# A change to a kernel

A Trainium2 kernel in raw Bass for eight cores. Each change is traced through the code before it is run; then its result is given, and at the end why.

## The inputs

From the reference program:

~~~python
kernel_name = 'mk_xattn_seq_d4_seqx_r4_e7bea6'
~~~

The reference program's inputs, by name, type and shape, before any split over the cores:

~~~text
x: float32 [8, 112, 256]
ctx_1024: float32 [8, 375, 256]
L0_xattn_sa_wq: float32 [256, 256]
L0_xattn_sa_bq: float32 [256]
L0_xattn_sa_wk: float32 [256, 256]
L0_xattn_sa_bk: float32 [256]
L0_xattn_sa_wv: float32 [256, 256]
L0_xattn_sa_bv: float32 [256]
L0_xattn_sa_wo: float32 [256, 256]
L0_xattn_sa_bo: float32 [256]
L0_xattn_ca_wq: float32 [256, 256]
L0_xattn_ca_bq: float32 [256]
L0_xattn_ca_wk: float32 [256, 256]
L0_xattn_ca_bk: float32 [256]
L0_xattn_ca_wv: float32 [256, 256]
L0_xattn_ca_bv: float32 [256]
L0_xattn_ca_wo: float32 [256, 256]
L0_xattn_ca_bo: float32 [256]
L0_xattn_ln1_g: float32 [256]
L0_xattn_ln1_b: float32 [256]
L0_xattn_ln2_g: float32 [256]
L0_xattn_ln2_b: float32 [256]
L0_xattn_ln3_g: float32 [256]
L0_xattn_ln3_b: float32 [256]
L0_xattn_router_w: float32 [256, 8]
L0_xattn_router_b: float32 [8]
L0_xattn_e_w1: float32 [8, 256, 1024]
L0_xattn_e_b1: float32 [8, 1024]
L0_xattn_e_w2: float32 [8, 1024, 256]
L0_xattn_e_b2: float32 [8, 256]
L1_xattn_ln1_g: float32 [256]
L1_xattn_ln1_b: float32 [256]
L1_xattn_ln2_g: float32 [256]
L1_xattn_ln2_b: float32 [256]
L1_xattn_ln3_g: float32 [256]
L1_xattn_ln3_b: float32 [256]
L1_xattn_a1_wq: float32 [256, 256]
L1_xattn_a1_wk: float32 [256, 256]
L1_xattn_a1_wv: float32 [256, 256]
L1_xattn_a1_wo: float32 [256, 256]
L1_xattn_a1_bo: float32 [256]
L1_xattn_a2_wq: float32 [256, 256]
L1_xattn_a2_wk: float32 [256, 256]
L1_xattn_a2_wv: float32 [256, 256]
L1_xattn_a2_wo: float32 [256, 256]
L1_xattn_a2_bo: float32 [256]
L1_xattn_ff_w1: float32 [256, 2048]
L1_xattn_ff_b1: float32 [2048]
L1_xattn_ff_w2: float32 [1024, 256]
L1_xattn_ff_b2: float32 [256]
L1_xattn_d_q1: float32 [1]
L1_xattn_d_k1: float32 [1]
L1_xattn_d_v1: float32 [1]
L1_xattn_d_w1: float32 [1]
L1_xattn_d_q2: float32 [1]
L1_xattn_d_k2: float32 [1]
L1_xattn_d_v2: float32 [1]
L1_xattn_d_w2: float32 [1]
L2_xattn_ln_g: float32 [256]
L2_xattn_ln_b: float32 [256]
L2_xattn_wq: float32 [256, 1024]
L2_xattn_bq: float32 [1024]
L2_xattn_wkv: float32 [256, 2048]
L2_xattn_bkv: float32 [2048]
L2_xattn_wo: float32 [1024, 256]
L2_xattn_bo: float32 [256]
L3_xattn_ln1_g: float32 [256]
L3_xattn_ln1_b: float32 [256]
L3_xattn_attn_qkv_w: float32 [768, 256]
L3_xattn_attn_qkv_b: float32 [768]
L3_xattn_attn_proj_w: float32 [256, 256]
L3_xattn_attn_proj_b: float32 [256]
L3_xattn_ln2_g: float32 [256]
L3_xattn_ln2_b: float32 [256]
L3_xattn_q_w: float32 [256, 256]
L3_xattn_q_b: float32 [256]
L3_xattn_k_w: float32 [256, 256]
L3_xattn_k_b: float32 [256]
L3_xattn_v_w: float32 [256, 256]
L3_xattn_v_b: float32 [256]
L3_xattn_ca_proj_w: float32 [256, 256]
L3_xattn_ca_proj_b: float32 [256]
L3_xattn_ln3_g: float32 [256]
L3_xattn_ln3_b: float32 [256]
L3_xattn_fc_w: float32 [1024, 256]
L3_xattn_fc_b: float32 [1024]
L3_xattn_proj_w: float32 [256, 1024]
L3_xattn_proj_b: float32 [256]
~~~

## The kernel

This version passes the check below. Parts that the changes do not touch are left out, as marked.

~~~python
from contextlib import ExitStack
import concourse.bass as bass
from concourse import mybir
F32 = mybir.dt.float32
BF16 = mybir.dt.bfloat16
F16 = mybir.dt.float16
U32 = mybir.dt.uint32
ALU = mybir.AluOpType
ACT = mybir.ActivationFunctionType
AX = mybir.AxisListType
NCORES = 8
T, D, M = 112, 256, 375
H = 16
HD, HD2 = D // H, 64
HT = 8
KT = D // 128
C, MC = 3, M // 3
E, FF = 8, 1024
FT = FF // 128
NG, GM = 2, FT // 2
MAGIC = 1.5 * 2.0 ** 23
EPS = 1e-5
NRING = 4
NP = 5
NT = 3
SLOTS = 4
HOME = [0, 1, 2, 3, "ff", "attn", 0, 1]
SLOT = KT * FF + FT * D
COLS = {}
# ... lines 30 to 44 left out
NCOL = sum(n for _, n in COLS.values())
ROWS = {name: i for i, name in enumerate([
# ... lines 47 to 49 left out
NROW = len(ROWS)
WEIGHTS = {
# ... lines 52 to 62 left out
    def __init__(self, name, kind, pre=None, res=None, quant=None, causal=False, cross=False, replace=False, **w):
        self.name, self.kind, self.pre, self.res = name, kind, pre, res
        self.quant, self.causal, self.cross, self.replace, self.w = quant, causal, cross, replace, w
        self.wide = kind == "wide"
        self.hd = HD2 if self.wide else HD
        self.per = 1 if cross else 4
        self.slots = H // self.per
        self.keys = M if cross else T
        self.chunk, self.chunks = (MC, C) if cross else (T, 1)
        self.halves = 2
# ... lines 73 to 78 left out
ROUTE = Layer("route", "route", pre=("L0_xattn_ln2_g", "L0_xattn_ln2_b"), replace=True)
L0LN = Layer("L0ln", "norm", pre=("L0_xattn_ln3_g", "L0_xattn_ln3_b"))
# ... lines 81 to 93 left out
L3CA = Layer("L3ca", "attn", pre=("L3_xattn_ln2_g", "L3_xattn_ln2_b"), res="L3_xattn_ca_proj_b", cross=True,
             q=("L3_xattn_q_w", 0), k=("L3_xattn_k_w", 0), v=("L3_xattn_v_w", 0), o=("L3_xattn_ca_proj_w", 0),
             bq=("L3_xattn_q_b", 0), bk=("L3_xattn_k_b", 0), bv=("L3_xattn_v_b", 0))
L3FF = Layer("L3ff", "gelu", pre=("L3_xattn_ln3_g", "L3_xattn_ln3_b"), res="L3_xattn_proj_b",
             w1=("L3_xattn_fc_w", 0), w2=("L3_xattn_proj_w", 0), b1=("L3_xattn_fc_b", 0))
LAYERS = [L0SA, L0CA, ROUTE, L0LN, L1A1, L1A2, L1FF, L2AT, L3SA, L3CA, L3FF]
BEFORE = {L.name: LAYERS[i - 1] for i, L in enumerate(LAYERS) if i}
SELF_ORDER = {
    "plain": "k0 q0 k1 s0 mx0 q1 s1 mx1 ex0 ex1 v s2 mx2 ve tp0 s3 mx3 rs0 te0 ex2 | tp1 av0 te1 ex3 | tp2 av1 te2 fin0 rs1 |"
             " tp3 av2 te3 tro0 | av3 |",
    "wide": "q0 q1 s0 mx0 q2 s1 mx1 ex0 q3 ex1 s2 mx2 tp0 s3 mx3 rs0 te0 ex2 | tp1 av0 te1 ex3 | tp2 av1 te2 fin0 rs1 |"
            " tp3 av2 te3 tro0 | av3 wh |",
    "quant": "k0 q0 v s0 mx0 s1 mx1 ve ex0 k1 q1 rc0 ex1 s2 mx2 sp0 rc1 s3 mx3 tp0 ex2 sp1 te0 | ex3 rc2 tp1 av0 sp2 te1 |"
             " rc3 tp2 av1 sp3 te2 fin0 | tp3 av2 te3 tro0 | av3 |",
}
def attention_steps(L, gap=(), after=(), fill=()):
    fill = list(fill)
# ... lines 111 to 131 left out
    else:
        for part in SELF_ORDER["wide" if L.wide else "quant" if L.quant else "plain"].split("|"):
            for word in part.split():
                kind = word.rstrip("0123456789")
                out.append((kind, L) + ((int(word[len(kind):]),) if len(kind) < len(word) else ()))
            out += fill.pop(0) if fill else []
    return out + [x for f in fill for x in f] + [("fin", L, 1), ("tro", L, 1)] + ([] if L.cross or L.wide else [("wh", L)]) + [("wo", L)]
def hidden_steps(L, gap=(), after=(), fill=()):
    fill = list(fill)
    out = [("ln", L)] + list(gap) + [("trx", L, 0), ("trx", L, 1), ("xb", L)] + list(after)
    for m in range(FT + 2):
        if m < FT:
            out += [("fg", L, m), ("fa", L, m)] if L.kind == "geglu" else [("fa", L, m)]
        if m >= 2:
            out.append(("f2", L, m - 2))
        if fill:
            out += fill.pop(0)
    return out + [("fx", L)]
def expert_steps(fill):
    out, groups = [], [(e, g) for e in range(E) for g in range(NG)]
    for i in range(len(groups) + 1):
# ... lines 153 to 163 left out
def context(L):
    keys = [[("kc", L, mt), ("kce", L, mt)] for mt in range(KT)]
    values = [[("vc", L, c), ("vce", L, c)] for c in range(C)]
    return keys, values
# ... lines 168 to 190 left out
RING = {"trx", "ctr", "q", "k", "v", "kc", "vc", "k2", "v2", "s", "tro", "wo", "fg", "fa", "eh", "bt", "rt1", "rt2", "rt3"}
EMPTIED_BY = {"v": "ve", "kc": "kce", "vc": "vce", "k2": "k2e", "v2": "v2e", "s": "ex"}
class Plan:
    def __init__(self):
        self.steps = network_steps()
        self.ring = self.order(lambda k, L: k in RING)
        self.slot = self.order(lambda k, L: k == "s")
        self.norm = self.order(lambda k, L: k in ("ln", "cl"))
        self.normed = self.order(lambda k, L: k == "ln")
        self.xb = self.order(lambda k, L: k == "xb")
        self.part = self.order(lambda k, L: k == "v2e" or k in ("ve", "kce", "vce") and not L.quant or k == "q" and L.cross and not L.quant)
        self.int = self.order(lambda k, L: k in ("q", "k", "ve", "kce", "vce") and bool(L.quant))
        self.raw_mask = self.order(lambda k, L: k == "k" and bool(L.quant))
        self.masked_q = self.order(lambda k, L: k == "qm")
        self.summed = self.order(lambda k, L: k == "rc")
        self.quant_max = self.order(lambda k, L: k == "mx" and bool(L.quant))
# ... lines 207 to 209 left out
                by = ("dve", "act") if not st[1].cross else ("act",)
                for eng in by:
                    counts[eng] += 1
                self.scaled[st[1].name, st[2]] = {eng: counts[eng] for eng in by}
        self.tp_act = self.order(lambda k, L: k == "te" and not L.quant)
        self.fin = self.order(lambda k, L: k == "fin")
        self.inverse = self.order(lambda k, L: k == "rs")
        self.y = self.order(lambda k, L: k in ("ew", "fx"))
        self.gate = self.order(lambda k, L: k == "fg")
    def order(self, wanted):
        out = {}
        for st in self.steps:
            if wanted(st[0], st[1]):
                out[self.key(st)] = len(out)
        return out
    @staticmethod
    def key(st):
        return (st[0], st[1].name if st[1] else "moe") + st[2:]
D_NAMES = ["L1_xattn_d_q1", "L1_xattn_d_k1", "L1_xattn_d_v1", "L1_xattn_d_w1",
           "L1_xattn_d_q2", "L1_xattn_d_k2", "L1_xattn_d_v2", "L1_xattn_d_w2"]
def network(nc, t, out):
    plan = Plan()
    steps, key_of = plan.steps, plan.key
    with ExitStack() as ctx:
        def sb(name, shape, dt=F32):
            return ctx.enter_context(nc.sbuf_tensor(name, shape, dt))
        def sem(name):
            return ctx.enter_context(nc.semaphore(name))
        def bank(name, dt=F32):
            return ctx.enter_context(nc.psum_tensor(name, [128, 512 if dt == F32 else 1024], dt))
        ident, ident16, identh = sb("ident", [128, 128]), sb("ident16", [128, 128], BF16), sb("identh", [128, 128], F16)
# ... lines 241 to 251 left out
        def col(name, i=0, n=1):
            return cols[:, COLS[name][0] + i:COLS[name][0] + i + n]
        def row(name):
            return rows[:, ROWS[name], :]
# ... lines 256 to 262 left out
        def span(buf, at, k, n):
            return buf[:, at:at + k * n].rearrange("p (k n) -> p k n", k=k)
# ... lines 265 to 277 left out
        LATE = [(2, L1_ATTN), (3, ["L2_xattn_wkv"]), ("ff", ["L1_xattn_ff_w1", "L1_xattn_ff_w2"]),
# ... lines 279 to 284 left out
                k, n = WEIGHTS[name][0] // 128, WEIGHTS[name][1]
                weight[name] = span(buf, at, k, n)
                at += k * n
        w_in = {name: sem("in_" + name) for name in weight}
        expert_in = [sem(f"expert_in{e}") for e in range(E)]
        x, xb, xn = sb("x", [T, D]), sb("xb", [T, D]), sb("xn", [T, D])
        hT = sb("hT", [128, KT, T])
        cT, ctok, cnT = sb("cT", [128, KT, M]), sb("ctok", [T, D]), sb("cnT", [128, KT, T])
        stats, mv, nrm = sb("stats", [T, 2, 6]), sb("mv", [T, 2, 2]), sb("nrm", [T, 2, 2])
        qT = sb("qT", [128, 8, T])
        qS = sb("q_split", [128, KT, 2, T], F16)
        qI = sb("q_int", [128, KT, T], BF16)
        raw = sb("raw", [128, 2, M])
# ... lines 298 to 307 left out
        P = sb("P", [128, NP, 4 * T])
        w2_low = sb("w2_low", [128, FT * D], F16)
        PT = sb("P_turned", [128, NT, 2 * 4 * T + 16], F16)
        PTI = PT[:].bitcast(BF16)
# ... lines 312 to 314 left out
        OT = sb("OT", [128, 8, T])
        hid = sb("hid", [128, 2, FT, T])
# ... lines 317 to 329 left out
        ring = [bank(f"ring{i}") for i in range(NRING)]
        TP = [bank(f"turned{i}") for i in range(2)]
        O = [bank(f"attn_out{i}") for i in range(2)]
        Y = O
        s = {n: sem(n) for n in [
            "ident_in", "cols_in", "half_in", "x_in", "ctx_in", "ctok_in", "rows_in", "route_in", "tables_done", "rows_done", "pad_done",
            "ring_full", "xb_done", "pool_chain", "dve_chain", "act_chain", "stat_done", "rstd_done", "xn_done", "ctok_normed",
            "part_done", "clipped", "int_done", "int_act", "q_masked", "max_done", "rq_done", "rc_done", "whole_max", "scaled_dve",
            "scaled_act", "tp_done", "tp_hi", "turned", "av_done",
            "inverse_done", "fin_done", "y_full", "y_free", "hid_split", "w2_high", "w2_split", "b1_high", "b1_split", "gate_full", "rt_max", "rt_exp", "rt_gap", "rt_w", "comb_done", "stored"]}
        ring_free = [sem(f"ring_free{i}") for i in range(NRING)]
        def ring_bank(key):
            return ring[plan.ring[key] % NRING]
        def ring_mark(key):
            return ring_free[plan.ring[key] % NRING]
        def wait_full(eng, key):
            eng.wait_ge(s["ring_full"], plan.ring[key] + 1)
        def wait_emptied(eng, key):
            u = plan.ring[key]
            eng.wait_ge(ring_free[u % NRING], u // NRING + 1)
        def wait_bank(eng, key):
            u = plan.ring[key]
            if u >= NRING:
                eng.wait_ge(ring_free[u % NRING], u // NRING)
        def wait_x(eng, L):
            if L is L0SA:
                eng.wait_ge(s["x_in"], 16)
            elif L is L0LN:
                eng.wait_ge(s["y_free"], plan.y["ew", "moe", E - 1] + 1)
            else:
                B = BEFORE[L.name]
                if B is L0LN:
                    eng.wait_ge(s["xn_done"], plan.normed["ln", B.name] + 1)
                elif "o" in B.w:
                    wait_emptied(eng, ("wo", B.name))
                else:
                    eng.wait_ge(s["y_free"], plan.y["fx", B.name] + 1)
        def wait_hT(eng, L, kind="trx"):
            for kt in range(KT):
                wait_emptied(eng, (kind, L.name, kt))
        def wait_weight(eng, w):
            eng.wait_ge(w_in[w[0]], 16)
        def wait_turned(eng, j):
            eng.wait_ge(s["turned"], j + 1)
        def wait_scaled(eng, L, n):
            for by, count in plan.scaled[L.name, n].items():
                eng.wait_ge(s["scaled_" + by], count)
        def wtile(w, kt, c0, n):
            return weight[w[0]][:, kt, w[1] + c0:w[1] + c0 + n]
        def parity(L):
            return LAYERS.index(L) % 2
        by_slot = {j: k for k, j in plan.slot.items()}
        def slot_before(j, back):
            return by_slot[j - back]
        layer_of = {L.name: L for L in LAYERS}
        def inv_delta(L, which):
            i = 4 * (L.quant - 1) + "qkvw".index(which)
            return dinv[:, i:i + 1]
        def raw_slot(key):
            return plan.int[key] % 2
        def wait_raw(eng, key):
            eng.wait_ge(s["int_done"], plan.int[key] - 1)
            done = sum(before[0] == "k" and v < plan.int[key] - 1 for before, v in plan.int.items())
            if done:
                eng.wait_ge(s["int_act"], done)
        def quant_source(st):
            kind, L = st[0], st[1]
            ringkey = ({"ve": "v", "kce": "kc", "vce": "vc"}.get(kind, kind), L.name) + st[2:]
            p, n = {"q": (128, T), "k": (128, T), "ve": (T, D), "kce": (128, M), "vce": (MC, D)}[kind]
            return ringkey, p, n, kind[0]
        def scores_in(L, n):
            return L.per * L.keys
        def load(sp, name):
            sp.dma_start(weight[name], t[name].rearrange("(k p) n -> p k n", p=128)).then_inc(w_in[name], 16)
        def load_expert(sp, e):
            for name, place in zip(("L0_xattn_e_w1", "L0_xattn_e_w2"), expert[e]):
                sp.dma_start(place, t[name][e].rearrange("(k p) n -> p k n", p=128)).then_inc(expert_in[e], 16)
        with nc.Block() as block:
            @block.sync
            def _(sp):
# ... lines 410 to 426 left out
                load(sp, "L0_xattn_router_w")
                sp.dma_start(ctok[:], t["ctx_1024"][0:T, :]).then_inc(s["ctok_in"], 16)
                sp.dma_start(iota[:], t["iota"]).then_inc(s["route_in"], 16)
                sp.dma_start(rb_row[:], t["L0_xattn_router_b"].rearrange("(o e) -> o e", o=1).to_broadcast([T, E])
# ... lines 431 to 436 left out
                for name in ("L3_xattn_k_w", "L3_xattn_v_w"):
                    load(sp, name)
                wait_full(sp, ("wo", "L0ca"))
                load_expert(sp, HOME.index("attn"))
                for e in range(SLOTS + 2, E):
                    sp.wait_ge(s["y_full"], plan.y["ew", "moe", HOME.index(HOME[e])] + 1)
                    load_expert(sp, e)
                for place, names in LATE:
                    last_use = E - 1 - HOME[::-1].index(place)
                    sp.wait_ge(s["y_full"], plan.y["ew", "moe", last_use] + 1)
                    for name in names:
                        load(sp, name)
                sp.wait_ge(s["y_free"], plan.y["fx", "L3ff"] + 1)
                sp.dma_start(out, x[:]).then_inc(s["stored"], 16)
                sp.wait_ge(s["stored"], 16)
            @block.tensor
            def _(pe):
                pe.wait_ge(s["ident_in"], 16)
                for st in steps:
                    kind, L, a, key = st[0], st[1], st[2:], key_of(st)
# ... lines 457 to 459 left out
                    if kind in ("trx", "ctr"):
                        src = ctok if kind == "ctr" else xn if L.pre else x
                        if kind == "ctr":
                            pe.wait_ge(s["ctok_normed"], 1)
                        elif L.pre:
                            pe.wait_ge(s["xn_done"], plan.normed["ln", L.name] + 1)
                        else:
                            wait_x(pe, L)
                        kt, = a
                        pe.transpose(to[:, 0:T], src[:, kt * 128:(kt + 1) * 128], ident[0:T, 0:T]).then_inc(s["ring_full"], 1)
                    elif kind in ("q", "k", "k2", "fg", "fa"):
                        m, = a
                        src = cnT if kind == "k2" else hT
                        w = L.w["w1" if kind[0] == "f" else kind[0]]
                        c0 = m * 128 + (FF if kind == "fg" else 0)
                        wait_weight(pe, w)
                        for i in range(2 if kind == "q" and L.wide else 1):
                            c = c0 + (m + i) * 128 if kind == "q" and L.wide else c0
                            for kt in range(KT):
                                wait_emptied(pe, ("ctr" if kind == "k2" else "trx", L.name, kt))
                                last = pe.matmul(to[:, i * T:(i + 1) * T], wtile(w, kt, c, 128), src[:, kt, :], start=kt == 0, stop=kt == KT - 1)
                        last.then_inc(s["ring_full"], 1)
                    elif kind in ("v", "v2"):
                        src, c0, n = (cnT, a[0] * D, D) if kind == "v2" else (hT, 0, D)
                        wait_weight(pe, L.w["v"])
                        for kt in range(KT):
                            wait_emptied(pe, ("ctr" if kind == "v2" else "trx", L.name, kt))
                            last = pe.matmul(to[0:T, 0:n], src[:, kt, :], wtile(L.w["v"], kt, c0, n),
                                             start=kt == 0, stop=kt == KT - 1)
                        last.then_inc(s["ring_full"], 1)
                    elif kind == "kc":
                        pe.wait_ge(s["ctx_in"], 16)
# ... lines 492 to 597 left out
                    elif kind == "tro":
                        half, = a
                        nk = 4 if L.wide else 1
                        pe.wait_ge(s["fin_done"], plan.fin["fin", L.name, half] + 1)
                        for i in range(nk):
                            last = pe.transpose(to[:, i * T:(i + 1) * T], Osb[:, half, i * 128:(i + 1) * 128], ident[0:T, 0:T])
                        last.then_inc(s["ring_full"], 1)
                    elif kind in ("wh", "wo"):
                        nk = 8 if L.wide else KT
                        key = ("wo", L.name)
                        half, to = int(kind == "wo"), ring_bank(key)
                        if kind == "wh":
                            wait_bank(pe, key)
                            wait_weight(pe, L.w["o"])
                        wait_emptied(pe, ("tro", L.name, half))
                        for kt in range(half * nk // 2, (half + 1) * nk // 2):
                            last = pe.matmul(to[0:T, 0:D], OT[:, kt, :], wtile(L.w["o"], kt, 0, D), start=kt == 0, stop=kt == nk - 1)
                        if half:
                            last.then_inc(s["ring_full"], 1)
                    elif kind == "f2":
                        m, = a
                        wait_emptied(pe, ("fa", L.name, m))
                        wait_weight(pe, L.w["w2"])
                        last = pe.matmul(Y[0][0:T, 0:D], hid[:, 0, m, :], wtile(L.w["w2"], m, 0, D), start=m == 0, stop=m == FT - 1)
                        if m == FT - 1:
                            last.then_inc(s["y_full"], 1)
                    elif kind == "eh":
                        e, g = a
                        at = e * FT + g * GM
                        pe.wait_ge(s["b1_split"], 1)
                        pe.matmul(to[:, 0:GM * T].rearrange("p (m n) -> p m n", m=GM), b1_parts[:],
                                  tile_rows[:, at:at + GM].unsqueeze(2).to_broadcast([128, GM, T]), start=True, stop=False)
                        pe.wait_ge(expert_in[e], 32)
                        wait_hT(pe, ROUTE)
                        for i in range(GM):
                            m = g * GM + i
                            for kt in range(KT):
                                last = pe.matmul(to[:, i * T:(i + 1) * T], expert[e][0][:, kt, m * 128:(m + 1) * 128],
                                                 hT[:, kt, :], start=False, stop=i == GM - 1 and kt == KT - 1)
                        last.then_inc(s["ring_full"], 1)
                    elif kind == "ey":
                        e, g = a
                        pe.wait_ge(s["hid_split"], e * NG + g + 1)
                        if g == 0 and e >= 2:
                            pe.wait_ge(s["y_free"], plan.y["ew", "moe", e - 2] + 1)
                        pe.wait_ge(s["w2_split"], e * NG + g + 1)
                        for m in range(g * GM, (g + 1) * GM):
# ... lines 645 to 652 left out
                    elif kind == "rt1":
                        wait_hT(pe, L)
                        wait_weight(pe, ("L0_xattn_router_w", 0))
                        for kt in range(KT):
                            last = pe.matmul(to[0:T, 0:E], hT[:, kt, :], router_w[:, kt, :], start=kt == 0, stop=kt == KT - 1)
                        last.then_inc(s["ring_full"], 1)
                    elif kind == "rt2":
                        pe.wait_ge(s["comb_done"], 1)
                        pe.transpose(to[0:E, 0:T], comb[:], ident[0:T, 0:T]).then_inc(s["ring_full"], 1)
                    elif kind == "rt3":
                        wait_emptied(pe, ("rt2", L.name))
                        pe.wait_ge(s["route_in"], 80)
                        pe.matmul(to[0:T, 0:D], cbT, eb2[:], start=True, stop=True).then_inc(s["ring_full"], 1)
            @block.scalar
            def _(act):
                act.wait_ge(s["pad_done"], 1)
                act.activation(touched[:], neghalf[:], ACT.Exp)
                for st in steps:
                    kind, L, a, key = st[0], st[1], st[2:], key_of(st)
                    if kind in RING and kind not in EMPTIED_BY:
                        frm = ring_bank(key)
                    if kind == "cols":
                        act.wait_ge(s["cols_in"], 16)
                    elif kind == "tables":
                        act.wait_ge(s["tables_done"], 1)
                    elif kind in ("ve", "kce", "vce") and L.quant:
                        ringkey, p, n, which = quant_source(st)
                        i = raw_slot(key)
                        wait_full(act, ringkey)
                        if plan.int[key] >= 2:
                            wait_raw(act, key)
                        act.activation(raw[0:p, i, 0:n], ring_bank(ringkey)[0:p, 0:n], ACT.Copy, bias=MAGIC,
                                       scale=inv_delta(L, which)[0:p]).then_inc(ring_mark(ringkey), 1)
                    elif kind == "k" and L.quant:
                        mt, = a
# ... lines 688 to 794 left out
                    elif kind == "rt2":
                        wait_full(act, key)
                        act.activation(cbT, frm[0:E, 0:T], ACT.Copy).then_inc(ring_mark(key), 1)
            @block.gpsimd
            def _(pool):
                chain = [0]
                def link(ins):
                    chain[0] += 1
                    ins.then_inc(s["pool_chain"], 1)
                    pool.wait_ge(s["pool_chain"], chain[0])
                pool.wait_ge(s["rows_in"], 16)
                link(pool.tensor_tensor(row("L0_xattn_ln1_b"), row("L0_xattn_ln1_b"), row("L0_xattn_ca_bo"), ALU.add))
                pool.wait_ge(s["pad_done"], 1)
                for st in steps:
                    kind, L, a, key = st[0], st[1], st[2:], key_of(st)
                    if kind == "cols":
                        pool.wait_ge(s["cols_in"], 16)
                    elif kind == "tables":
                        pool.wait_ge(s["tables_done"], 1)
                    elif kind == "xb" and L.replace:
                        pool.wait_ge(s["xn_done"], plan.normed["ln", L.name] + 1)
                        link(pool.tensor_tensor(xb[:], xn[:], row(L.pre[0]), ALU.mult))
                        pool.tensor_tensor(xb[:], xb[:], row(L.pre[1]), ALU.add).then_inc(s["xb_done"], 1)
                    elif kind == "xb":
                        if L.pre:
                            pool.wait_ge(s["xn_done"], plan.normed["ln", L.name] + 1)
                        else:
                            wait_x(pool, L)
                        pool.tensor_tensor(xb[:], x[:], row(L.res), ALU.add).then_inc(s["xb_done"], 1)
                    elif kind in ("ln", "cl"):
                        i = plan.norm[key]
                        pool.wait_ge(s["stat_done"], i + 1)
                        slot = kind == "cl"
                        pool.tensor_tensor(nrm[:, slot, 1:2], nrm[:, slot, 0:1], neghalf[0:T, :], ALU.pow).then_inc(s["rstd_done"], 1)
                    elif kind == "mx" and L.quant:
                        n, = a
                        j = plan.slot["s", L.name, n]
                        pool.wait_ge(s["whole_max"], plan.quant_max[key] + 1)
                        if j >= 4:
                            wait_emptied(pool, slot_before(j, 4))
                        pool.tensor_scalar(negm[:, j % 4, 0:L.per], negmax[:, j % 4, 0:L.per],
                                           dmul[0:T, 2 * (L.quant - 1):2 * L.quant - 1], None, ALU.mult).then_inc(s["max_done"], 1)
                    elif kind == "rc":
                        n, = a
                        j = plan.slot["s", L.name, n]
                        pool.wait_ge(s["rc_done"], plan.summed[key] + 1)
                        if plan.summed[key] >= 4:
                            before = slot_before(j, 4)
                            wait_scaled(pool, layer_of[before[1]], before[2])
                        pool.tensor_scalar(rq[:, j % 4, 0:L.per], rsum[:, j % 4, 0:L.per], inv_delta(L, "w")[0:T], None, ALU.mult
                                           ).then_inc(s["rq_done"], 1)
            @block.vector
            def _(dve):
                chain = [0]
                def link(ins):
                    chain[0] += 1
                    ins.then_inc(s["dve_chain"], 1)
                    dve.wait_ge(s["dve_chain"], chain[0])
                dve.memset(neghalf[:], -0.5)
                dve.memset(PT[:], 0.0).then_inc(s["pad_done"], 1)
                for st in steps:
# ... lines 856 to 860 left out
                    elif kind == "tables":
# ... lines 862 to 867 left out
                        at = COLS[L2AT.w["bk"][0]][0] + L2AT.w["bk"][1]
                        dve.tensor_tensor(wide_bias[:], cols[:, at:at + 8].unsqueeze(2).to_broadcast([128, 8, 2]),
                                          wide_masks.unsqueeze(1).to_broadcast([128, 8, 2]), ALU.mult)
                        dve.tensor_scalar(magic_masked[:], masks, -MAGIC, None, ALU.mult).then_inc(s["tables_done"], 1)
                    elif kind in ("ln", "cl"):
                        i, slot = plan.norm[key], kind == "cl"
                        src, dst = (ctok, ctok) if slot else (x, xn)
                        if slot:
                            dve.wait_ge(s["ctok_in"], 16)
                        else:
                            wait_x(dve, L)
                        link(dve.bn_stats(stats[:, slot, :], src[:]))
                        link(dve.bn_aggr(mv[:, slot, :], stats[:, slot, :]))
                        r = nrm[:, slot, :]
                        dve.tensor_scalar(r[:, 0:1], mv[:, slot, 1:2], EPS, None, ALU.add).then_inc(s["stat_done"], 1)
                        if slot:
                            continue
                        if L is L0LN:
                            dve.wait_ge(s["rows_in"], 16)
                            link(dve.scalar_tensor_tensor(xn[:], src[:], mv[:, slot, 0:1], row(L.pre[0]), ALU.subtract, ALU.mult))
                        dve.wait_ge(s["rstd_done"], i + 1)
                        if L is L0LN:
                            dve.scalar_tensor_tensor(x[:], xn[:], r[:, 1:2], row(L.pre[1]), ALU.mult, ALU.add).then_inc(s["xn_done"], 1)
                        else:
                            dve.tensor_scalar(dst[:], src[:], mv[:, slot, 0:1], r[:, 1:2], ALU.subtract, ALU.mult
                                              ).then_inc(s["xn_done"], 1)
                    elif kind == "cln":
                        i = plan.norm["cl", L.name]
                        dve.wait_ge(s["rstd_done"], i + 1)
                        dve.tensor_scalar(ctok[:], ctok[:], mv[:, 1, 0:1], nrm[:, 1, 1:2], ALU.subtract, ALU.mult
                                          ).then_inc(s["ctok_normed"], 1)
                    elif kind in ("trx", "ctr"):
                        kt, = a
                        wait_full(dve, key)
                        dst = (cnT if kind == "ctr" else hT)[:, kt, :]
                        if L.pre:
                            ins = dve.tensor_scalar(dst, frm[:, 0:T], col(L.pre[0], kt), col(L.pre[1], kt), ALU.mult, ALU.add)
                        else:
                            ins = dve.tensor_copy(dst, frm[:, 0:T])
                        ins.then_inc(ring_mark(key), 1)
                    elif kind in ("q", "k", "ve", "kce", "vce") and L.quant:
                        ringkey, p, n, which = quant_source(st)
                        r = raw[0:p, raw_slot(key), 0:n]
                        if kind in ("q", "k"):
# ... lines 912 to 914 left out
                            dve.tensor_scalar(r, ring_bank(ringkey)[0:p, 0:n], inv_delta(L, which)[0:p], MAGIC, ALU.mult, ALU.add
                                              ).then_inc(ring_mark(ringkey), 1)
                        wait_emptied(dve, ringkey)
                        dve.tensor_scalar(r, r, MAGIC - 128.0, MAGIC + 127.0, ALU.max, ALU.min).then_inc(s["clipped"], 1)
# ... lines 919 to 1034 left out
                    elif kind == "fin":
# ... lines 1036 to 1045 left out
                        else:
                            dve.wait_ge(s["inverse_done"], plan.inverse["rs", L.name, half] + 1)
                            dve.wait_ge(s["av_done"], last_slot + 1)
                            ins = dve.tensor_tensor(Osb[:, half, 0:w].rearrange("p (h d) -> p h d", h=nh),
                                                    src.rearrange("p (h d) -> p h d", h=nh),
                                                    rout[:, hs].unsqueeze(2).to_broadcast([T, nh, L.hd]), ALU.mult)
                        ins.then_inc(s["fin_done"], 1)
                    elif kind == "tro":
                        half, = a
# ... lines 1055 to 1061 left out
                                ins = dve.tensor_scalar(OT[:, half, :], frm[:, 0:T], bias, None, ALU.add)
                            else:
                                ins = dve.tensor_tensor(dst, src, bias.unsqueeze(2).to_broadcast([128, nk, T]), ALU.add)
                        else:
                            ins = dve.tensor_copy(dst, src)
                        ins.then_inc(ring_mark(key), 1)
                    elif kind == "wo":
                        wait_full(dve, key)
                        dve.wait_ge(s["xb_done"], plan.xb["xb", L.name] + 1)
                        dve.tensor_tensor(x[:], frm[0:T, 0:D], xb[:], ALU.add).then_inc(ring_mark(key), 1)
                    elif kind == "fx":
                        dve.wait_ge(s["y_full"], plan.y[key] + 1)
                        dve.wait_ge(s["xb_done"], plan.xb["xb", L.name] + 1)
                        dve.tensor_tensor(x[:], Y[0][0:T, 0:D], xb[:], ALU.add).then_inc(s["y_free"], 1)
                    elif kind == "fa" and L.kind == "geglu":
                        m, = a
                        wait_full(dve, key)
                        wait_emptied(dve, ("fg", L.name, m))
                        dve.scalar_tensor_tensor(hid[:, 0, m, :], frm[:, 0:T], col(L.w["b1"][0], m), gate[:, m % 2, :],
                                                 ALU.add, ALU.mult).then_inc(ring_mark(key), 1)
                    elif kind == "ws":
                        e, g = a
                        ms = slice(g * GM, (g + 1) * GM)
                        dve.wait_ge(s["w2_high"], e * NG + g + 1)
                        dve.tensor_tensor(w2_halves[e % 2][1][:, ms, :], expert[e][1][:, ms, :], w2_halves[e % 2][0][:, ms, :],
                                         ALU.subtract).then_inc(s["w2_split"], 1)
                    elif kind == "bt":
                        dve.wait_ge(s["b1_high"], 1)
                        dve.wait_ge(s["half_in"], 16 * 3)
                        dve.tensor_tensor(b1_parts[64:128, :], frm[64:128, 0:128], b1_parts[64:128, :], ALU.subtract
                                          ).then_inc(ring_mark(key), 1)
                        dve.tensor_tensor(tile_rows[:], identh[:, 0:64], identh[:, 64:128], ALU.add).then_inc(s["b1_split"], 1)
                    elif kind == "eh":
                        e, g = a
# ... lines 1096 to 1139 left out
_NAMES = ["L0_xattn_e_w1", "L0_xattn_e_w2", "L0_xattn_e_b2", "L0_xattn_router_b"]
def kernel(**inputs):
# ... lines 1142 to 1153 left out
    arrays["causal16"] = _np.tile(_np.where(_np.tri(T) > 0, 0.0, -1e30), (1, 4)).astype(bf16)
    arrays["iota"] = _np.tile(_np.arange(E, dtype=_np.float32), (T, 1))
    masks = (_np.arange(128)[:, None] // HD == _np.arange(HT)).astype(_np.float32)
    wide = (_np.arange(128)[:, None] // HD2 == _np.arange(2)).astype(_np.float32)
# ... lines 1158 to 1172 left out
    for name, a in list(arrays.items()) + list(per_core.items()):
# ... lines 1174 to 1177 left out
        aps[name] = nc.dram_tensor(f"in_{name}_dram", one.shape, mybir.dt.from_np(one.dtype), kind="ExternalInput").ap()
    out = nc.dram_tensor("out_dram", (T, D), F32, kind="ExternalOutput").ap()
# ... lines 1180 to 1183 left out
~~~

## The check

Each version is built for the chip and then run in the instruction-level simulator with its race detector on. The run must end, and the outputs must be finite and agree with the reference within bounds. A version can fail by a data race, a semaphore race, a deadlock, NaN or inf, wrong values, a read of memory that it has not written, or a refusal by the build. The simulator fills memory that was never written with NaN and refuses most reads of bytes that still belong to an earlier tile. The race detector takes semaphore waits and drains, with what follows from them, as order. Queue order serves between TensorE's matmuls and transposes, except in the row-tile case below; on another engine it does not order a compute instruction's write after an earlier compute instruction's read, whatever the distance. It also counts as data races, when nothing orders them, two engines on one PSUM bank and 32-partition quadrant, reads included; two matmuls from different row tiles of one tiling mode into one bank and quadrant; and two Pool instructions in which different Q7 cores both read or both write the same 16 partitions, the cores being counted from each operand's start partition. A wait on an engine's compute instruction covers its earlier compute instructions. Most reads of SBUF or PSUM bytes last written under another tensor's name are refused, padding included.

## Change 1, to the kernel above

~~~diff
--- before.py
+++ after.py
@@ -135,11 +135,14 @@
                 kind = word.rstrip("0123456789")
                 out.append((kind, L) + ((int(word[len(kind):]),) if len(kind) < len(word) else ()))
             out += fill.pop(0) if fill else []
-    return out + [x for f in fill for x in f] + [("fin", L, 1), ("tro", L, 1)] + ([] if L.cross or L.wide else [("wh", L)]) + [("wo", L)]
+    out += [x for f in fill for x in f] + [("rx", L)] + ([] if L.cross or L.wide else [("wh", L)])
+    return out + [("fin", L, 1), ("tro", L, 1), ("wo", L)]
 def hidden_steps(L, gap=(), after=(), fill=()):
     fill = list(fill)
     out = [("ln", L)] + list(gap) + [("trx", L, 0), ("trx", L, 1), ("xb", L)] + list(after)
     for m in range(FT + 2):
+        if m == 2:
+            out.append(("rx", L))
         if m < FT:
             out += [("fg", L, m), ("fa", L, m)] if L.kind == "geglu" else [("fa", L, m)]
         if m >= 2:
@@ -197,6 +200,7 @@
         self.slot = self.order(lambda k, L: k == "s")
         self.norm = self.order(lambda k, L: k in ("ln", "cl"))
         self.normed = self.order(lambda k, L: k == "ln")
+        self.whole = self.order(lambda k, L: k == "xb" and L.replace)
         self.xb = self.order(lambda k, L: k == "xb")
         self.part = self.order(lambda k, L: k == "v2e" or k in ("ve", "kce", "vce") and not L.quant or k == "q" and L.cross and not L.quant)
         self.int = self.order(lambda k, L: k in ("q", "k", "ve", "kce", "vce") and bool(L.quant))
@@ -213,6 +217,7 @@
                 self.scaled[st[1].name, st[2]] = {eng: counts[eng] for eng in by}
         self.tp_act = self.order(lambda k, L: k == "te" and not L.quant)
         self.fin = self.order(lambda k, L: k == "fin")
+        self.copied = self.order(lambda k, L: k == "ln" and not L.replace and BEFORE[L.name] not in (ROUTE, L0LN))
         self.inverse = self.order(lambda k, L: k == "rs")
         self.y = self.order(lambda k, L: k in ("ew", "fx"))
         self.gate = self.order(lambda k, L: k == "fg")
@@ -288,6 +293,7 @@
         w_in = {name: sem("in_" + name) for name in weight}
         expert_in = [sem(f"expert_in{e}") for e in range(E)]
         x, xb, xn = sb("x", [T, D]), sb("xb", [T, D]), sb("xn", [T, D])
+        diag = sb("diag", [T, T])
         hT = sb("hT", [128, KT, T])
         cT, ctok, cnT = sb("cT", [128, KT, M]), sb("ctok", [T, D]), sb("cnT", [128, KT, T])
         stats, mv, nrm = sb("stats", [T, 2, 6]), sb("mv", [T, 2, 2]), sb("nrm", [T, 2, 2])
@@ -333,7 +339,7 @@
         Y = O
         s = {n: sem(n) for n in [
             "ident_in", "cols_in", "half_in", "x_in", "ctx_in", "ctok_in", "rows_in", "route_in", "tables_done", "rows_done", "pad_done",
-            "ring_full", "xb_done", "pool_chain", "dve_chain", "act_chain", "stat_done", "rstd_done", "xn_done", "ctok_normed",
+            "ring_full", "xb_done", "pool_chain", "dve_chain", "act_chain", "stat_read", "stat_done", "x_copied", "rstd_done", "xn_done", "xn_whole", "ctok_normed",
             "part_done", "clipped", "int_done", "int_act", "q_masked", "max_done", "rq_done", "rc_done", "whole_max", "scaled_dve",
             "scaled_act", "tp_done", "tp_hi", "turned", "av_done",
             "inverse_done", "fin_done", "y_full", "y_free", "hid_split", "w2_high", "w2_split", "b1_high", "b1_split", "gate_full", "rt_max", "rt_exp", "rt_gap", "rt_w", "comb_done", "stored"]}
@@ -352,18 +358,29 @@
             if u >= NRING:
                 eng.wait_ge(ring_free[u % NRING], u // NRING)
         def wait_x(eng, L):
+            B = BEFORE.get(L.name)
             if L is L0SA:
                 eng.wait_ge(s["x_in"], 16)
             elif L is L0LN:
                 eng.wait_ge(s["y_free"], plan.y["ew", "moe", E - 1] + 1)
+            elif B is L0LN:
+                eng.wait_ge(s["xn_done"], plan.normed["ln", B.name] + 1)
+            elif "o" in B.w:
+                wait_full(eng, ("wo", B.name))
             else:
-                B = BEFORE[L.name]
-                if B is L0LN:
-                    eng.wait_ge(s["xn_done"], plan.normed["ln", B.name] + 1)
-                elif "o" in B.w:
-                    wait_emptied(eng, ("wo", B.name))
-                else:
-                    eng.wait_ge(s["y_free"], plan.y["fx", B.name] + 1)
+                eng.wait_ge(s["y_full"], plan.y["fx", B.name] + 1)
+        def x_of(L):
+            B = BEFORE.get(L.name)
+            if B in (None, ROUTE, L0LN):
+                return x[:]
+            return (ring_bank(("wo", B.name)) if "o" in B.w else Y[0])[0:T, 0:D]
+        def wait_copied(eng, L):
+            eng.wait_ge(s["x_copied"], plan.copied["ln", L.name] + 1)
+        def x_mark(L):
+            B = BEFORE[L.name]
+            if B in (ROUTE, L0LN):
+                return None
+            return ring_mark(("wo", B.name)) if "o" in B.w else s["y_free"]
         def wait_hT(eng, L, kind="trx"):
             for kt in range(KT):
                 wait_emptied(eng, (kind, L.name, kt))
@@ -466,7 +483,21 @@
                         else:
                             wait_x(pe, L)
                         kt, = a
-                        pe.transpose(to[:, 0:T], src[:, kt * 128:(kt + 1) * 128], ident[0:T, 0:T]).then_inc(s["ring_full"], 1)
+                        if kind == "trx" and L.pre:
+                            pe.matmul(to[:, 0:T], xn[:, kt * 128:(kt + 1) * 128], diag[:], start=True, stop=True
+                                      ).then_inc(s["ring_full"], 1)
+                        else:
+                            pe.transpose(to[:, 0:T], src[:, kt * 128:(kt + 1) * 128], ident[0:T, 0:T]).then_inc(s["ring_full"], 1)
+                    elif kind == "rx":
+                        pe.wait_ge(s["xb_done"], plan.xb["xb", L.name] + 1)
+                        if "o" in L.w:
+                            key = ("wo", L.name)
+                            opens = not (L.cross or L.wide)
+                            if opens:
+                                wait_bank(pe, key)
+                            pe.matmul(ring_bank(key)[0:T, 0:D], ident[0:T, 0:T], xb[:], start=opens, stop=False)
+                        else:
+                            pe.matmul(Y[0][0:T, 0:D], ident[0:T, 0:T], xb[:], start=True, stop=False)
                     elif kind in ("q", "k", "k2", "fg", "fa"):
                         m, = a
                         src = cnT if kind == "k2" else hT
@@ -611,14 +642,15 @@
                             wait_weight(pe, L.w["o"])
                         wait_emptied(pe, ("tro", L.name, half))
                         for kt in range(half * nk // 2, (half + 1) * nk // 2):
-                            last = pe.matmul(to[0:T, 0:D], OT[:, kt, :], wtile(L.w["o"], kt, 0, D), start=kt == 0, stop=kt == nk - 1)
+                            last = pe.matmul(to[0:T, 0:D], OT[:, kt, :], wtile(L.w["o"], kt, 0, D),
+                                             start=kt == 0 and (L.cross or L.wide), stop=kt == nk - 1)
                         if half:
                             last.then_inc(s["ring_full"], 1)
                     elif kind == "f2":
                         m, = a
                         wait_emptied(pe, ("fa", L.name, m))
                         wait_weight(pe, L.w["w2"])
-                        last = pe.matmul(Y[0][0:T, 0:D], hid[:, 0, m, :], wtile(L.w["w2"], m, 0, D), start=m == 0, stop=m == FT - 1)
+                        last = pe.matmul(Y[0][0:T, 0:D], hid[:, 0, m, :], wtile(L.w["w2"], m, 0, D), start=False, stop=m == FT - 1)
                         if m == FT - 1:
                             last.then_inc(s["y_full"], 1)
                     elif kind == "eh":
@@ -675,6 +707,13 @@
                         act.wait_ge(s["cols_in"], 16)
                     elif kind == "tables":
                         act.wait_ge(s["tables_done"], 1)
+                    elif kind == "trx" and L.pre and a[0] == 1:
+                        wait_full(act, key)
+                        act.activation(hT[:, 1, :], frm[:, 0:T], ACT.Identity, bias=col(L.pre[1], 1), scale=col(L.pre[0], 1)
+                                       ).then_inc(ring_mark(key), 1)
+                    elif kind == "ln" and x_mark(L) and not L.replace:
+                        act.wait_ge(s["stat_read"], plan.norm[key] + 1)
+                        act.activation(x[:], x_of(L), ACT.Copy).then_inc(s["x_copied"], 1)
                     elif kind in ("ve", "kce", "vce") and L.quant:
                         ringkey, p, n, which = quant_source(st)
                         i = raw_slot(key)
@@ -812,12 +851,14 @@
                     elif kind == "tables":
                         pool.wait_ge(s["tables_done"], 1)
                     elif kind == "xb" and L.replace:
-                        pool.wait_ge(s["xn_done"], plan.normed["ln", L.name] + 1)
-                        link(pool.tensor_tensor(xb[:], xn[:], row(L.pre[0]), ALU.mult))
+                        pool.wait_ge(s["xn_whole"], plan.whole["xb", L.name] + 1)
+                        link(pool.tensor_tensor(xb[:], xb[:], row(L.pre[0]), ALU.mult))
                         pool.tensor_tensor(xb[:], xb[:], row(L.pre[1]), ALU.add).then_inc(s["xb_done"], 1)
                     elif kind == "xb":
                         if L.pre:
                             pool.wait_ge(s["xn_done"], plan.normed["ln", L.name] + 1)
+                            if x_mark(L):
+                                wait_copied(pool, L)
                         else:
                             wait_x(pool, L)
                         pool.tensor_tensor(xb[:], x[:], row(L.res), ALU.add).then_inc(s["xb_done"], 1)
@@ -871,26 +912,32 @@
                         dve.tensor_scalar(magic_masked[:], masks, -MAGIC, None, ALU.mult).then_inc(s["tables_done"], 1)
                     elif kind in ("ln", "cl"):
                         i, slot = plan.norm[key], kind == "cl"
-                        src, dst = (ctok, ctok) if slot else (x, xn)
                         if slot:
                             dve.wait_ge(s["ctok_in"], 16)
+                            src = ctok[:]
                         else:
                             wait_x(dve, L)
-                        link(dve.bn_stats(stats[:, slot, :], src[:]))
+                            src = x_of(L)
+                        dve.bn_stats(stats[:, slot, :], src).then_inc(s["stat_read"], 1)
+                        dve.wait_ge(s["stat_read"], i + 1)
                         link(dve.bn_aggr(mv[:, slot, :], stats[:, slot, :]))
-                        r = nrm[:, slot, :]
-                        dve.tensor_scalar(r[:, 0:1], mv[:, slot, 1:2], EPS, None, ALU.add).then_inc(s["stat_done"], 1)
+                        dve.tensor_scalar(nrm[:, slot, 0:1], mv[:, slot, 1:2], EPS, None, ALU.add).then_inc(s["stat_done"], 1)
                         if slot:
                             continue
+                        mean, rstd = mv[:, 0, 0:1], nrm[:, 0, 1:2]
                         if L is L0LN:
                             dve.wait_ge(s["rows_in"], 16)
-                            link(dve.scalar_tensor_tensor(xn[:], src[:], mv[:, slot, 0:1], row(L.pre[0]), ALU.subtract, ALU.mult))
+                            link(dve.scalar_tensor_tensor(xn[:], src, mean, row(L.pre[0]), ALU.subtract, ALU.mult))
+                            dve.wait_ge(s["rstd_done"], i + 1)
+                            dve.scalar_tensor_tensor(x[:], xn[:], rstd, row(L.pre[1]), ALU.mult, ALU.add).then_inc(s["xn_done"], 1)
+                            continue
+                        if x_mark(L) and not L.replace:
+                            wait_copied(dve, L)
+                        ins = dve.tensor_scalar(xn[:], src, mean, None, ALU.subtract)
+                        if x_mark(L):
+                            ins.then_inc(x_mark(L), 1)
                         dve.wait_ge(s["rstd_done"], i + 1)
-                        if L is L0LN:
-                            dve.scalar_tensor_tensor(x[:], xn[:], r[:, 1:2], row(L.pre[1]), ALU.mult, ALU.add).then_inc(s["xn_done"], 1)
-                        else:
-                            dve.tensor_scalar(dst[:], src[:], mv[:, slot, 0:1], r[:, 1:2], ALU.subtract, ALU.mult
-                                              ).then_inc(s["xn_done"], 1)
+                        dve.tensor_scalar(diag[:], ident[0:T, 0:T], rstd, None, ALU.mult).then_inc(s["xn_done"], 1)
                     elif kind == "cln":
                         i = plan.norm["cl", L.name]
                         dve.wait_ge(s["rstd_done"], i + 1)
@@ -898,6 +945,8 @@
                                           ).then_inc(s["ctok_normed"], 1)
                     elif kind in ("trx", "ctr"):
                         kt, = a
+                        if kind == "trx" and L.pre and kt == 1:
+                            continue
                         wait_full(dve, key)
                         dst = (cnT if kind == "ctr" else hT)[:, kt, :]
                         if L.pre:
@@ -1065,14 +1114,11 @@
                         else:
                             ins = dve.tensor_copy(dst, src)
                         ins.then_inc(ring_mark(key), 1)
-                    elif kind == "wo":
-                        wait_full(dve, key)
-                        dve.wait_ge(s["xb_done"], plan.xb["xb", L.name] + 1)
-                        dve.tensor_tensor(x[:], frm[0:T, 0:D], xb[:], ALU.add).then_inc(ring_mark(key), 1)
-                    elif kind == "fx":
+                    elif kind == "xb" and L.replace:
+                        dve.tensor_scalar(xb[:], xn[:], nrm[:, 0, 1:2], None, ALU.mult).then_inc(s["xn_whole"], 1)
+                    elif kind == "fx" and L is L3FF:
                         dve.wait_ge(s["y_full"], plan.y[key] + 1)
-                        dve.wait_ge(s["xb_done"], plan.xb["xb", L.name] + 1)
-                        dve.tensor_tensor(x[:], Y[0][0:T, 0:D], xb[:], ALU.add).then_inc(s["y_free"], 1)
+                        dve.tensor_copy(x[:], Y[0][0:T, 0:D]).then_inc(s["y_free"], 1)
                     elif kind == "fa" and L.kind == "geglu":
                         m, = a
                         wait_full(dve, key)
~~~

### Trace

1. The diff, hunk by hunk.
- `attention_steps`: adds `rx`, and the tail becomes `rx, wh, fin 1, tro 1, wo`.
- `hidden_steps`: `rx` at m == 2.
- `Plan`: new orders `whole` and `copied`.
- Buffers: `diag` [112,112] F32, 448 bytes per partition.
- Semaphores: `stat_read`, `x_copied`, `xn_whole`.
- `wait_x` now waits for a full PSUM result; `x_of`, `wait_copied` and `x_mark` are new.
- PE: `trx` is a matmul with `diag`; `rx` adds `xb` into the `wo` bank or `Y[0]`; starts of `wh`/`wo` and `f2` change.
- ACT: takes `trx 1` into `hT[:,1,:]` and copies PSUM into `x`.
- Pool: the replace form of `xb` scales `xb`; the other form also waits for `x_copied`.
- DVE: new `ln` chain, a replace `xb` step, no `wo` add, `fx` only for L3FF.

2. Does `BEFORE[L.name]` break on L0SA? `copied` and `x_mark` index it for an `ln`. Pool folds `L0_xattn_ca_bo` into the `ln1_b` row, ROUTE is ln2 and L0LN is ln3, which fits a post-norm first block where L0SA has no `pre` and no `ln`. The layer lines and the head of `attention_steps` are left out, so this is consistent but not proven.

3. New operands. `trx`: `xn[:, 128 columns]` is stationary with K = 112 and M = 128, `diag[:]` is 112 by 112, output 128 x 112. The result at (d, t) is xn[t,d] * rstd[t], the transpose of the normalised row. `rx`: the identity against `xb` gives [112, 256], 1024 bytes, within one bank. `bn_stats` and `tensor_scalar` take one PSUM input each. ACT reads PSUM and writes SBUF with [128,1] scale and bias. All are legal.

4. Who loads `ident` before DVE builds `diag`? DVE has no printed wait on `ident_in`. The first such `ln` follows L0SA, and `wait_x` waits for `ring_full` of its `wo`; PE began with `pe.wait_ge(s["ident_in"], 16)`. That PE increment carries the order.

5. Statistics chain. For norm index i, `bn_stats` increments `stat_read`, and DVE waits i + 1 before `bn_aggr`; `cl` also increments it and is counted in `plan.norm`, so counts match. `mv` is guarded by `link`. The mean subtraction reads `mv` after that. `diag` reads rstd after `rstd_done` i + 1.

6. PSUM sharing between ACT and DVE on the `wo` bank. DVE reads it in `bn_stats`; ACT waits `stat_read` and copies; DVE waits `x_copied` before its second read, then increments `ring_mark`. The three reads never overlap. For replace layers ACT does nothing and DVE reads alone. `copied` excludes replace layers and those after ROUTE or L0LN, the same set as the ACT condition, so counts start at 1 for the first copied layer and stay aligned.

7. Accumulation in the plain order. `rx` calls `wait_bank` on the `wo` key, then starts with `start=True`; `wh` has kt = 0 with `start` False; `tro 1` takes the preceding ring bank, (u-1) mod 4; `wo` has kt = 1, no start. The Trainium skill's PSUM page says the first matmul clears bits over its bank and quadrants; 112 rows cover all four quadrants both times, so the sum holds. In wide, `wh` stands inside the order string, starts, and `rx` adds. For cross the `wh` position is left out, but the tail omits it, so it must be emitted earlier.

8. FF. `rx` comes at m = 2 before `f2 0`; all eight `f2` use `start=False`, the last has stop. Could `rx` overwrite `O[0]` while attention `fin` reads it? `rx` waits for `xb_done`, Pool waited for this layer's `xn_done`, and that DVE increment follows the earlier `fin` reads and `wo` completion. Closed.

9. Reuse of `Y[0]` after L1FF. L2AT's `ln` reads it with DVE, ACT, DVE. Its attention matmuls need `hT`, which needs `xn_done`, set after both engines' reads. `y_free` gets eight `ew` increments, then L1FF's from the L2AT `ln`, then L3FF's from `fx`; the store waits for exactly that last count.

10. Who writes `x`? L0CA and ROUTE replace it, so they take PSUM only. L0LN writes `x` after experts; L1A1 reads that. Later layers get it from ACT, and Pool waits for `x_copied`. ACT overwriting `x` against Pool's previous `xb` read: Pool `xb_done`, PE `rx`, `wo` or `y_full`, DVE, `stat_read`, ACT. Ordered. The `ew` lines are left out.

11. Buffers `xb`, `xn`, `diag`. The next write of each comes after the previous layer's final PE result, and PE's `rx` and `trx` reads precede that result. The replace step has DVE read its own `xn`, where the vector page says queue order does not make a read after write safe. In the printed `hidden_steps` form `trx 0` sits between: PE waits `xn_done`, DVE waits `ring_full`, which closes it. For L0CA and ROUTE the placement of `xb` is left out. Pool then waits `xn_whole` before scaling in place, with a `link` between its two instructions.

12. `trx 1` on ACT. `hT[:,1,:]` is overwritten after `wait_full`, which follows the PE readers of the old content. PE waits for both halves separately. `ring_free` has increments from two engines, but use u + 4 is filled only after use u is freed, so increments on one semaphore are ordered. DVE skips `trx 1` exactly when ACT takes it. ACT passes the `cols` wait by step order.

13. Deadlock. The `wo` bank is now freed at the next `ln`. PE would block only at the fourth following ring use, and in the printed `hidden_steps` `ln` is the first step. DVE waits ACT at the same step, ACT waits an earlier DVE instruction. `rx` before `fin 1` waits only for Pool's earlier `xb` and for use u-4. No cycle appears; `network_steps` is left out.

14. Values: the residual added in F32 on PE and the scale applied after subtraction change rounding only. Final `x` is the copy of `Y[0]`, which holds residual and bias.

15. Weighing. No fault follows from the printed lines. The riskiest new access is the PSUM result read by both ACT and DVE before its bank is released; `wait_copied(dve, L)` ahead of the subtraction closes it. What remains open is hidden placement of `xb` and `ln`. The forecast is a pass.

Verdict before the run: it passes the check (chance of passing: 80 in 100).

### Result

The version passed the check. It also gave the right result on a Trainium2 chip.

## Why change 1 passed

A near version failed with a data race:

~~~text
RaceCondition: Single-core race (core 0)
READ(xn) without proper synchronization with prior op WRITE(xn) which is DVE instruction #187, but this READ is only synchronized with DVE instructions through #186.
Prior Instruction I-3711 : DVE TensorScalarPtr wait:S[rows_in]>=16 out=[dt.float32@xn_set:[[256, 112], [1, 256]]] in=[dt.float32@x_set:[[256, 112], [1, 256]], dt.float32@mv_set:[[4, 112], [1, 1]], dt.float32@rows_set+1536:[[3840, 112], [1, 256]]] op0=AluOpType.subtract reverse0=False op1=AluOpType.mult reverse1=False apply_transpose=False is_tensor_scalar_addr=False is_scalar_tensor_tensor=True is_tensor_tensor_scan=False negate_second_output=False 
[cut]
~~~

From that version to this one (the hunks that bear on the fault; 9 others are left out):

~~~diff
--- before.py
+++ after.py
@@ -933,10 +928,10 @@
                         if L is L0LN:
                             dve.wait_ge(s["rows_in"], 16)
-                            dve.scalar_tensor_tensor(xn[:], src, mean, row(L.pre[0]), ALU.subtract, ALU.mult)
+                            link(dve.scalar_tensor_tensor(xn[:], src, mean, row(L.pre[0]), ALU.subtract, ALU.mult))
                             dve.wait_ge(s["rstd_done"], i + 1)
                             dve.scalar_tensor_tensor(x[:], xn[:], rstd, row(L.pre[1]), ALU.mult, ALU.add).then_inc(s["xn_done"], 1)
                             continue
-                        if x_mark(L) and BEFORE[L.name] not in REPLACED:
-                            wait_copied(dve, BEFORE[L.name])
+                        if x_mark(L) and not L.replace:
+                            wait_copied(dve, L)
                         ins = dve.tensor_scalar(xn[:], src, mean, None, ALU.subtract)
                         if x_mark(L):
~~~

The rule is that DVE queue order does not make a read after write safe; a wait on the writer's own semaphore does. It comes from the vector page of the Trainium skill and from the message.

The place is the L0LN arm. DVE writes `xn` with `scalar_tensor_tensor(xn[:], src, mean, row(L.pre[0]), ...)` and reads it in the next compute instruction, which writes `x`. Between them stands `dve.wait_ge(s["rstd_done"], i + 1)`. Pool raises `rstd_done` after waiting for `stat_done`, which DVE increments one instruction before the `xn` write. That wait therefore covers DVE only up to the EPS add.

The near version's message says this: the write is DVE #187 and the read is synchronized through #186. The printed write waits on `rows_in` and has op0 subtract, op1 mult, so it is this instruction. The reader is cut off; the next printed instruction that reads `xn[:]` is the following `scalar_tensor_tensor`, and its wait on `rstd_done` reaches exactly the instruction before the write, which is the #186 of the message.

The version here wraps the write in `link(...)`, which increments `dve_chain` and waits for it. The kernel before the change had the same `link`.

The plain arm needs none: `diag` is built from `ident` and rstd, and its `xn_done` also covers the earlier `xn` subtraction for PE.

The trace in hindsight. No step closed the L0LN pair: step 5 followed `mv` and rstd but never the `xn` write and read behind `link`. Step 15 named only the PSUM pair of step 6 and the hidden placement of `xb` and `ln` as risks. Step 11 is false in "The next write of each comes after the previous layer's final PE result": L0LN has no PE result in the printed code, and L1A1's write of `xn` is ordered by `xn_done` through `elif B is L0LN`. The order still holds. The `y_free` count in step 9 recounts to 8 + 1 + 1 = 10. Steps 2, 7, 10, 11 and 13 rest partly on left-out lines; the pass settles their doubts about placement and deadlock for the simulator, and the right result on the chip agrees.

To carry over. When a LayerNorm chain on DVE is rewritten, check for each result read by a later DVE instruction that an explicit drain stands between them or that the wait between them follows from the writer or from a later DVE compute instruction, not from an instruction issued before it, as `rstd_done` does here.
